# A change to a kernel

A Trainium2 kernel in Tile for eight cores. Each change is traced through the code before it is run; then its result is given, and at the end why.

## The inputs

From the reference program:

~~~python
kernel_name = 'mk_perceiver_d1_seqx_r2_6412f3'
~~~

The reference program's inputs, by name, type and shape, before any split over the cores:

~~~text
x: bfloat16 [1, 512, 1024]
ctx_512: bfloat16 [1, 8192, 256]
L0_xattn_Wq: bfloat16 [1024, 1024]
L0_xattn_Wkv_expand: bfloat16 [2048, 256]
L0_xattn_Wout: bfloat16 [1024, 1024]
L0_attn_w_gate: bfloat16 [5632, 1024]
L0_attn_norm_gate: bfloat16 [1024]
L0_attn_w_down: bfloat16 [1024, 2816]
L0_attn_norm_down: bfloat16 [2816]
L0_ffn_rms_weight: bfloat16 [1024]
L0_ffn_router_w: bfloat16 [1024, 8]
L0_ffn_w_gate: bfloat16 [8, 1024, 512]
L0_ffn_w_up: bfloat16 [8, 1024, 512]
L0_ffn_w_down: bfloat16 [8, 512, 1024]
L0_ffn_sw_gate: bfloat16 [1024, 512]
L0_ffn_sw_up: bfloat16 [1024, 512]
L0_ffn_sw_down: bfloat16 [512, 1024]
~~~

## The kernel

This version passes the check below. Parts that the changes do not touch are left out, as marked.

~~~python
from concourse import mybir
import concourse.bass as bass
from concourse.masks import make_identity
BF = mybir.dt.bfloat16
F32 = mybir.dt.float32
I32 = mybir.dt.int32
ALU = mybir.AluOpType
ACT = mybir.ActivationFunctionType
AX = mybir.AxisListType
G = [list(range(8))]
F16 = mybir.dt.float16
MAGIC = 1536.0
ALL = ("core_a", "core_b", "hbm")
CAP = 32
MAN = {mybir.EngineType.PE, mybir.EngineType.DVE, mybir.EngineType.Activation, mybir.EngineType.SP}
def input_shard_spec():
    return {
        "L0_xattn_Wq": (ALL, None),
        "L0_xattn_Wout": (ALL, None),
        "L0_attn_w_down": (None, ALL),
        "L0_attn_norm_down": (ALL,),
    }
def bcast(ap, p):
    return bass.AP(ap.tensor, ap.offset, [[0, p]] + [list(d) for d in ap.ap])
def kernel(tc, ins, outs):
    nc = tc.nc
    pid = nc.sync.partition_id()
    pid_a = nc.scalar.partition_id()
    V, A, T, PL = nc.vector, nc.scalar, nc.tensor, nc.gpsimd
    share = {
        "gn": ("gn", 1), "yb": ("gn", 1),
        "probs": ("R", 1), "yr": ("R", 1),
        "woT": ("W", 1), "xa": ("W", 1),
        "pT": ("J", 1), "zf": ("hn", 1), "maskf": ("z3", 1),
        "xT": ("A", 1), "qx": ("A", 1), "wab": ("WAB", 1), "wdab": ("WAB", 1), "swg": ("WAB", 1),
        "xt": ("xt", 1), "swd": ("xt", 1), "wqc": ("wqc", 1), "z2": ("wqc", 1), "junk": ("junk", 1), "x3": ("junk", 1), "er": ("A", 1), "sd": ("J", 1), "eb": ("gn", 1),
        "fe_g": ("eg", 1), "eg": ("eg", 1), "fe_u": ("eu", 1), "eu": ("eu", 1), "fe_d": ("ed", 1), "ed": ("ed", 1),
    }
    with tc.sbuf_pool(name="sb", bufs=1) as sb, tc.psum_pool(name="ps", bufs=1) as ps:
        def S(name, shape, dt=BF):
            tag, bufs = share.get(name, (name, 1))
            return sb.tile(shape, dt, name=name, tag=tag, bufs=bufs)
        def SB(name, shape, dt, tag, bufs=2):
            return sb.tile(shape, dt, name=name, tag=tag, bufs=bufs)
        def P(name, shape=None, dt=F32, tag="mm", bufs=5):
            return ps.tile(shape or [128, 512], dt, name=name, tag=tag, bufs=bufs)
        def PT(name, shape):
            return ps.tile(shape, BF, name=name, tag="tp", bufs=2)
        def exch(dst, src, pat, kind, stream=None):
            with tc.collective(replica_groups=G, shared_outs=[dst], sems=1, stream=stream) as cc:
                (r,) = cc.sems
                inc = cc.remote_dma_broadcast_einops(dst, src, remote_sem=r, **{kind: pat})
                cc.wait_inc(r, inc, acquire=[dst])
        def after(inst, dep):
            tc.add_manual_dep(
                inst.ins, dep.ins.name,
                mybir.DependencyInfo(mybir.DependencyClass.Sync, mybir.DependencyReason.DATA),
                reason="hold the load",
            )
        def load(out, in_, dep=None, eng=None):
            i = (eng or nc.sync).dma_start(out=out, in_=in_)
            if dep is not None:
                after(i, dep)
            return i
        lo, hi = slice(0, 64), slice(64, 128)
        halves = (lo, hi)
        region = tc.manual_schedule(engines=MAN)
        region.__enter__()
        zb = S("zb", [128, 512])
        V.memset(zb[:], 0.0)
        def warm(n):
            p = P("warm")
            for _ in range(n):
                T.matmul(p[:], lhsT=zb[:, :128], rhs=zb[:], start=True, stop=True)
        wq = S("wq", [128, 1024])
# ... lines 76 to 83 left out
        xt = S("xt", [128, 4, 1024])
# ... lines 85 to 92 left out
        gn = S("gn", [128, 6, 1024])
        wg_in = ins["L0_attn_w_gate"]
        def load_gn(h, part, dep=None):
            r0 = pid * 352 + 2816 * h
            if part == 0:
                load(gn[:, 3 * h : 3 * h + 2, :], wg_in[bass.ds(r0, 256), :].rearrange("(a p) f -> p a f", p=128), dep)
            else:
                load(gn[:96, 3 * h + 2, :], wg_in[bass.ds(r0 + 256, 96), :], dep)
        identf = S("identf", [128, 128], F32)
        make_identity(nc, identf[:])
        ident = S("ident", [128, 128])
# ... lines 104 to 108 left out
        phalf = S("phalf", [128, 4], F32)
        PL.memset(phalf[:], 0.5)
        def power(name, in_ap, n, e):
            o = S(name, [128, n], F32)
            PL.tensor_tensor(out=o[:], in0=in_ap, in1=e[:, :n], op=ALU.pow)
            return o
        def lnstats(name, src):
            st = S(name + "_st", [128, 12], F32)
            V.bn_stats(st[:, 0:6], src)
            V.tensor_copy(st[lo, 6:12], st[hi, 0:6])
            V.tensor_copy(st[hi, 6:12], st[lo, 0:6])
            mv = S(name + "_mv", [128, 2], F32)
            V.bn_aggr(mv[:], st[:])
            return mv
        def transpose_halves(name, src):
            pt = PT(name + "_p", [128, 4, 2, 64])
            for kk in range(4):
                T.transpose(pt[:, kk].rearrange("p h i -> p (h i)"), src[:, 128 * kk : 128 * kk + 128], ident[:])
            o = S(name, [128, 8, 64])
            V.tensor_copy(o[:].rearrange("p (h kk) i -> p kk h i", h=2), pt[:])
            return o
        zf = S("zf", [128, 128], F32)
        PL.memset(zf[:], 0.0)
        maskf = S("maskf", [128, 128], F32)
        PL.affine_select(out=maskf[:], in_=zf[:], pattern=[[-1, 128]], compare_op=ALU.is_ge, fill=-1e30, base=0, channel_multiplier=1)
        mask = S("mask", [128, 128])
        PL.tensor_copy(mask[:], maskf[:])
        onesf = S("onesf", [128, 128], F32)
        PL.memset(onesf[:], 1.0)
        ones = S("ones", [128, 128])
        PL.memset(ones[:], 1.0)
        trif = S("trif", [64, 64], F32)
        PL.affine_select(out=trif[:], in_=onesf[:64, :64], pattern=[[1, 64]], compare_op=ALU.is_gt, fill=0.0, base=0, channel_multiplier=-1)
        tri = S("tri", [64, 64])
        V.scalar_tensor_tensor(out=tri[:], in0=identf[:64, :64], scalar=-1000.0, in1=trif[:], op0=ALU.mult, op1=ALU.add)
        iota = S("iota", [128, CAP], F32)
        PL.iota(iota[:], pattern=[[1, CAP]], base=-1000, channel_multiplier=0, allow_small_or_imprecise_dtypes=True)
        mod16 = S("mod16", [128, 16], F32)
        V.tensor_reduce(out=mod16[:], in_=identf[:].rearrange("q (r p) -> q p r", p=16), axis=AX.X, op=ALU.add)
        mine8 = S("mine8", [128, 8], F32)
        V.tensor_reduce(out=mine8[:], in_=identf[:].rearrange("q (r p) -> q r p", p=16), axis=AX.X, op=ALU.add)
        div4 = S("div4", [64, 16], F32)
        V.tensor_reduce(out=div4[:], in_=identf[:64, :64].rearrange("q (j t) -> q j t", t=4), axis=AX.X, op=ALU.add)
        mod4 = S("mod4", [64, 4], F32)
        V.tensor_reduce(out=mod4[:], in_=identf[:64, :64].rearrange("q (j t) -> q t j", t=4), axis=AX.X, op=ALU.add)
        rep4 = S("rep4", [64, 128], F32)
        PL.tensor_copy(rep4[:].rearrange("i (r j) -> i r j", r=8), div4[:].unsqueeze(1).to_broadcast([64, 8, 16]))
        sel = S("sel", [128, 4, 64])
        PL.memset(sel[:], 0.0)
        for t in range(4):
            PL.tensor_copy(sel[:, t, t::4], mod16[:])
        rsx = S("rsx", [64, 8, 1], F32)
        rsq = S("rsq", [128, 4, 1], F32)
        ln1_st = S("ln1_st", [128, 12], F32)
        mv1 = S("mv1", [128, 2], F32)
        v1 = S("v1", [128, 1], F32)
        warm(7)
        junk = S("junk", [128, 512])
        wqm = S("wqm", [128, 1], F32)
        V.tensor_reduce(out=wqm[:], in_=wq[:], axis=AX.X, op=ALU.add)
        wqc = S("wqc", [128, 1024])
        got_q = V.tensor_scalar(wqc[:], wq[:], 1024.0, wqm[:], op0=ALU.mult, op1=ALU.subtract)
        for h in range(2):
            load(ngb[halves[h], :], bcast(ins["L0_attn_norm_gate"][512 * h : 512 * h + 512], 64), got_q)
        def evac2(dst, pt, n):
            i = V.tensor_copy(dst[:, : n // 2], pt[:, : n // 2])
            A.copy(dst[:, n // 2 :], pt[:, n // 2 :])
            return i
        U16 = mybir.dt.uint16
        ctxT = S("ctxT", [128, 2, 512])
# ... lines 179 to 195 left out
        def tr_ctx():
            pt = PT("ctxT_p", [128, 2, 512])
            for k in range(2):
                for a in range(4):
                    T.transpose(pt[:, k, 128 * a : 128 * a + 128], ctx[:, a, 128 * k : 128 * k + 128], ident[:])
            evac2(ctxT, pt, 2)
        marks = []
        def tr_rows(name, dst, src, full=False):
            pt = PT(name, [128, 8, 128])
            for k in range(8):
                T.transpose(pt[:, k, :], src[:, 128 * k : 128 * k + 128], ident[:])
            if full:
                V.tensor_copy(dst, pt[:])
            else:
                marks.append(evac2(dst, pt, 8))
        def tr_wkv():
            pt = PT("wkvT_p", [128, 2, 2, 128])
            for k in range(2):
                for j in range(2):
                    T.transpose(pt[:, k, j, :], wkv[:, j, 128 * k : 128 * k + 128], ident[:])
            V.tensor_copy(wkvT[:], pt[:])
        def tr_x(i):
            tr_rows(f"xT_p{i}", xT[:, i], xt[:, i, :], full=(i <= 1))
        def q_pe(i):
            st["q", i] = P(f"pq{i}", [128, 128])
            for k in range(8):
                T.matmul(st["q", i][:], lhsT=wqT[:, k, :], rhs=xT[:, i, k, :], start=(k == 0), stop=(k == 7))
        def q_ev(i):
            pq = st["q", i]
            return V.tensor_copy(qT[:, 128 * i : 128 * i + 128], pq[:])
        def s_pe(i):
            n = 128 * (i + 1)
            for h in range(2):
                hp = halves[h]
                if i > 0:
                    st["bank", h] = P(f"s{h}{i}")
                p_s = st["bank", h] if i > 0 else st["bank", h][:, 256:384]
                T.matmul(p_s[:, :n], lhsT=qT[hp, 128 * i : n], rhs=kT[hp, 0:n], start=True, stop=False)
                T.matmul(p_s[:, n - 128 : n], lhsT=ident[:], rhs=mask[:], start=False, stop=True)
                st["s", i, h] = p_s
        def mx(i):
            n = 128 * (i + 1)
            for h in range(2):
                c = 2 * i + h
                V.tensor_reduce(out=nmx[:, c : c + 1], in_=st["s", i, h][:, :n], axis=AX.X, op=ALU.max, negate=True)
            if i == 3:
                V.tensor_copy(rsq[lo], rsx[:, 0::2])
                V.tensor_copy(rsq[hi], rsx[:, 1::2])
            V.tensor_scalar_mul(nmb[:, 2 * i : 2 * i + 2], nmx[:, 2 * i : 2 * i + 2], rsq[:, i, :])
        def ex(i):
            n = 128 * (i + 1)
            for h in range(2):
                c = 2 * i + h
                A.activation(probs[:, h, i, :n], st["s", i, h][:, :n], ACT.Exp, bias=nmb[:, c : c + 1], scale=rsq[:, i, :], accum_out=ssum[:, c : c + 1])
        def rc(i):
            V.reciprocal(rsum[:, 2 * i : 2 * i + 2], ssum[:, 2 * i : 2 * i + 2])
            for h in range(2):
                c = 2 * i + h
                V.tensor_scalar(dia[:, c, :], ident[:], rsum[:, c : c + 1], None, op0=ALU.mult)
        def tp_pe(i):
            for h in range(2):
                c = 2 * i + h
                if h == 0 or i > 1:
                    bank = P(f"pt{h}{i}")
                p_t = bank if i > 1 else bank[:, 256 * h : 256 * h + 256]
                for j in range(i + 1):
                    T.matmul(p_t[:, 128 * j : 128 * j + 128], lhsT=probs[:, h, i, 128 * j : 128 * j + 128], rhs=dia[:, c, :], start=True, stop=True)
                st["t", i, h] = p_t
        def ev_p(i):
            n = 128 * (i + 1)
            if i > 0:
                A.copy(pT[:, 0, i, :n], st["t", i, 0][:, :n])
            else:
                V.tensor_copy(pT[:, 0, i, :n], st["t", i, 0][:, :n])
            A.copy(pT[:, 1, i, :n], st["t", i, 1][:, :n])
        def p_v(i):
            for j in range(i + 1):
                for h in range(2):
                    T.matmul(po[halves[h], 128 * i : 128 * i + 128], lhsT=vv[:, j, 64 * h : 64 * h + 64], rhs=pT[:, h, i, 128 * j : 128 * j + 128], start=(j == 0), stop=(j == i))
        def abs_and(i):
            p = 96 if i % 3 == 2 else 128
            V.tensor_scalar(wab[:p, i, :].bitcast(U16), gn[:p, i, :].bitcast(U16), 0x7FFF, None, op0=ALU.bitwise_and)
        def abs_pe(i):
            p = 96 if i % 3 == 2 else 128
            for c in range(2):
                T.matmul(pabs[:], lhsT=ones[:p, :], rhs=wab[:p, i, 512 * c : 512 * c + 512], start=(i == 0 and c == 0), stop=(i == 5 and c == 1))
# ... lines 282 to 376 left out
        at = S("at", [128, 8, 64])
# ... lines 378 to 384 left out
        wst = S("wst", [128, 1], F32)
        A.activation(junk[:, :512], pabs[:], ACT.Copy, accum_out=wst[:])
        wsta = S("wsta", [128, 8], F32)
        exch(wsta[:], wst[:], "R p f -> S p (R f)", "repeat")
        A.activation(dum[:], zb[:1, :1], ACT.Silu)
        def wmean(name, allsum, n):
            s = S(name + "_s", [128, 1], F32)
            V.tensor_reduce(out=s[:], in_=allsum, axis=AX.X, op=ALU.add)
            m = S(name + "_m", [128, 3], F32)
            V.tensor_scalar(m[:, 0:1], s[:], 1.0 / n, 1e-5, op0=ALU.mult, op1=ALU.max)
            V.reciprocal(m[:, 1:2], m[:, 0:1])
            V.tensor_scalar_mul(m[:, 2:3], m[:, 0:1], -1.0)
            return m
        def tern_clip(w, m):
            return V.tensor_scalar(w, w, m[:, 2:3], m[:, 0:1], op0=ALU.max, op1=ALU.min)
        def tern_round(w, m):
            return V.tensor_scalar(w, w, m[:, 1:2], 192.0, op0=ALU.mult, op1=ALU.add)
        gnA, gnB = gn[:, :, 0:512], gn[:, :, 512:1024]
        region.__exit__(None, None, None)
        region = tc.manual_schedule(engines=MAN | {mybir.EngineType.Pool})
        region.__enter__()
        x2 = S("x2", [128, 512], F32)
        py = P("py", tag="acc", bufs=1)
        T.matmul(py[:], lhsT=ident[:], rhs=xs[:], start=True, stop=False)
        for k in range(8):
            for h in range(2):
                mm = T.matmul(py[halves[h], :], lhsT=aT[:, k, :], rhs=woT[:, 4 * h : 4 * h + 4, k, :], start=False, stop=(k == 7))
                if k + h == 0:
                    got_aT = mm
        eg = S("eg", [128, 8, 512])
        load(eg[:], ins["L0_ffn_w_gate"][bass.ds(pid, 1)].rearrange("o (a p) f -> p (o a) f", p=128), got_aT)
        eu = S("eu", [128, 8, 512])
        load(eu[:], ins["L0_ffn_w_up"][bass.ds(pid, 1)].rearrange("o (a p) f -> p (o a) f", p=128), got_aT)
        ed = S("ed", [128, 4, 1024])
        edv = ins["L0_ffn_w_down"][bass.ds(pid, 1)].rearrange("o (a p) f -> p (o a) f", p=128)
        ql = S("ql", [128, 9, 64])
# ... lines 421 to 424 left out
        pwd = P("pwd", [128, 1])
        T.matmul(pwd[:], lhsT=onesf[:], rhs=wsd[:], start=True, stop=True)
        A.copy(qlf[:, 4:5], pwd[:])
        mv2 = lnstats("ln2", py[:])
        v2 = S("v2", [128, 1], F32)
        PL.tensor_scalar(v2[:], mv2[:, 1:2], 1.0 + 1e-8, 1e-13, op0=ALU.mult, op1=ALU.add)
        sq2 = power("sq2", v2[:], 1, phalf)
        fl2 = S("fl2", [128, 1], F32)
        PL.tensor_scalar(fl2[:], sq2[:], 1e-5, 0.0, op0=ALU.mult, op1=ALU.add)
        c2 = power("c2", v2[:], 1, mhalf)
        z2 = S("z2", [128, 512], F32)
        V.scalar_tensor_tensor(out=z2[:], in0=py[:], scalar=mv2[:, 0:1], in1=ngb[:], op0=ALU.subtract, op1=ALU.mult)
        A.copy(x2[:], py[:])
        am2 = S("am2", [128, 2], F32)
        V.tensor_reduce(out=am2[:, 0:1], in_=z2[:], axis=AX.X, op=ALU.max, apply_absolute_value=True)
        V.tensor_copy(am2[lo, 1:2], am2[hi, 0:1])
        V.tensor_copy(am2[hi, 1:2], am2[lo, 0:1])
        am2m = S("am2m", [128, 1], F32)
        V.tensor_max(am2m[:], am2[:, 0:1], am2[:, 1:2])
        a2 = S("a2", [128, 1], F32)
        V.tensor_scalar(a2[:], am2m[:], fl2[:], 1.0 / 127.0, op0=ALU.max, op1=ALU.mult)
        dq1 = S("dq1", [64, 4], F32)
        V.tensor_scalar(dq1[:], mod4[:], a2[:64], c2[:64], op0=ALU.mult, op1=ALU.mult)
        sc2 = S("sc2", [128, 1], F32)
        V.reciprocal(sc2[:], a2[:])
        wmg = wmean("wmg", wsta[:], 5632 * 1024)
        pdq = P("pdq", [128, 4])
        T.matmul(pdq[:], lhsT=rep4[:], rhs=dq1[:], start=True, stop=True)
        A.copy(qlf[:, 0:4], pdq[:])
        qn = S("qn", [128, 512], F16)
        V.tensor_scalar(qn[:], z2[:], sc2[:], MAGIC, op0=ALU.mult, op1=ALU.add)
        pqt = ps.tile([128, 4, 2, 64], F16, name="qnT_p", tag="tp", bufs=2)
        for kk in range(4):
            T.transpose(pqt[:, kk].rearrange("p h i -> p (h i)"), qn[:, 128 * kk : 128 * kk + 128], ident16[:])
        mkw = S("mkw", [128, 8], F32)
        tern_clip(gn[:, 0:3, 0:512], wmg)
        V.tensor_scalar_add(ql[:, 0:8, :].rearrange("p (h kk) i -> p kk h i", h=2), pqt[:], -MAGIC)
        qx = S("qx", [128, 9, 8, 64])
        qxf = qx[:, 8, :, 0:16].bitcast(F32)
        exch(qx[:].bitcast(F32), ql[:].bitcast(F32), "R p k t -> S p k R t", "repeat")
        warm(8)
        tern_clip(gn[:, 3:6, 0:512], wmg)
        got_b = tern_round(gnA, wmg)
        load(ed[:], edv, got_b)
        swg = S("swg", [128, 8, 512])
        load(swg[:], ins["L0_ffn_sw_gate"].rearrange("(a p) f -> p a f", p=128), got_b)
        swu = S("swu", [128, 8, 512])
        load(swu[:], ins["L0_ffn_sw_up"].rearrange("(a p) f -> p a f", p=128), got_b)
        V.tensor_scalar_mul(mkw[:], mine8[:], wmg[:, 0:1])
        tern_clip(gnB, wmg)
        tern_round(gnB, wmg)
        gT = S("gT", [128, 8, 2, 352])
        def gate_T(k):
            pt = PT(f"gT_p{k}", [128, 2, 352]) if k % 2 == 0 else P(f"gT_p{k}", [128, 2, 352], BF)
            for h in range(2):
                for j in range(3):
                    n = 128 if j < 2 else 96
                    T.transpose(pt[:, h, 128 * j : 128 * j + n], gn[:n, 3 * h + j, 128 * k : 128 * k + 128], ident[:n, :n])
            if k in (2, 4, 6):
                V.tensor_scalar_add(gT[:, k, :, :], pt[:], -192.0)
            else:
                A.activation(gT[:, k, :, :], pt[:], ACT.Copy, bias=-192.0)
        for k in range(8):
            gate_T(k)
        dqm = S("dqm", [128, 4, 8], F32)
        V.tensor_tensor(out=dqm[:], in0=qxf[:, :, 0:4].rearrange("p r t -> p t r"), in1=mkw[:].unsqueeze(1).to_broadcast([128, 4, 8]), op=ALU.mult)
        dqa = S("dqa", [128, 4], F32)
        V.tensor_reduce(out=dqa[:], in_=dqm[:], axis=AX.X, op=ALU.add)
        wmd = wmean("wmd", qxf[:, :, 4], 2816 * 1024)
        tern_clip(wdn[:], wmd)
        tern_round(wdn[:], wmd)
        hw = S("hw", [128, 4, 352], F32)
# ... lines 497 to 506 left out
        def down_T(j):
            n = 128 if j < 2 else 96
            pt = P(f"dT_p{j}", [128, 1024], BF)
            for a in range(8):
                T.transpose(pt[:n, 128 * a : 128 * a + 128], wdn[:, a, 128 * j : 128 * j + n], ident[:])
            if j == 1:
                V.tensor_scalar_add(dT[:n, j, :], pt[:n, :], -192.0)
            else:
                A.activation(dT[:n, j, :], pt[:n, :], ACT.Copy, bias=-192.0)
        def ffn1(t):
            pg = P(f"pg{t}", [128, 352])
            pu = P(f"pu{t}", [128, 352])
            for k in range(8):
                l = qx[:, k, :, :].rearrange("p r t -> p (r t)")[:, t::4]
                mm = T.matmul(pg[:], lhsT=l, rhs=gT[:, k, 0, :], start=(k == 0), stop=(k == 7))
                if k == 0:
                    marks.append(mm)
                T.matmul(pu[:], lhsT=l, rhs=gT[:, k, 1, :], start=(k == 0), stop=(k == 7))
            return pg, pu
        def post1_a(t, pg, pu):
            sg = SB(f"sg{t}", [128, 352], F32, "sg")
            A.activation(sg[:], pg[:], ACT.Silu, scale=dqa[:, t : t + 1])
            hh = SB(f"hh{t}", [128, 352], F32, "hh")
            V.scalar_tensor_tensor(out=hh[:], in0=pu[:], scalar=dqa[:, t : t + 1], in1=sg[:], op0=ALU.mult, op1=ALU.mult)
            st["hh", t] = hh
        def post1_b(t):
            hh = st["hh", t]
            jk = SB(f"jk{t}", [128, 352], BF, "jk")
            A.activation(jk[:], hh[:], ACT.Square, accum_out=fst[:, t, 0:1])
            V.tensor_mul(hw[:, t, :], hh[:], ndb[:])
            V.tensor_reduce(out=fst[:, t, 1:2], in_=hw[:, t, :], axis=AX.X, op=ALU.max, apply_absolute_value=True)
        def post1(t, pg, pu):
            post1_a(t, pg, pu)
            post1_b(t)
        def send_stats(t0, t1):
            exch(fsa[:, t0:t1], fst[:, t0:t1], "R p t f -> S p t R f", "repeat")
        def stats_a(t0, t1):
            n = t1 - t0
            ssq = S(f"ssq{t0}", [128, n], F32)
            V.tensor_reduce(out=ssq[:], in_=fsa[:, t0:t1, :, 0], axis=AX.X, op=ALU.add)
            v3 = S(f"v3{t0}", [128, n], F32)
            V.tensor_scalar(v3[:], ssq[:], 1.0 / 2816, 1e-8, op0=ALU.mult, op1=ALU.add)
            st["r3", t0] = power(f"r3{t0}", v3[:], n, mhalf)
            st["v3", t0] = v3
            amx = S(f"amx{t0}", [128, n], F32)
            V.tensor_reduce(out=amx[:], in_=fsa[:, t0:t1, :, 1], axis=AX.X, op=ALU.max)
            st["amx", t0] = amx
        def stats_b(t0, t1):
            n = t1 - t0
            v3, r3, amx = st["v3", t0], st["r3", t0], st["amx", t0]
            sq3 = S(f"sq3{t0}", [128, n], F32)
            V.scalar_tensor_tensor(out=sq3[:], in0=v3[:], scalar=1e-5 / 127.0, in1=r3[:], op0=ALU.mult, op1=ALU.mult)
            a3 = S(f"a3{t0}", [128, n], F32)
            V.scalar_tensor_tensor(out=a3[:], in0=amx[:], scalar=1.0 / 127.0, in1=sq3[:], op0=ALU.mult, op1=ALU.max)
            V.reciprocal(s3[:, t0:t1], a3[:])
            V.scalar_tensor_tensor(out=dq3[:, t0:t1], in0=a3[:], scalar=wmd[:, 0:1], in1=r3[:], op0=ALU.mult, op1=ALU.mult)
        def quant(t):
            return V.tensor_scalar(hq[:, t, :], hw[:, t, :], s3[:, t : t + 1], MAGIC, op0=ALU.mult, op1=ALU.add)
        def tr_h(t):
            pt = ps.tile([128, 3, 128], F16, name=f"hq_p{t}", tag="tp", bufs=2)
            for j in range(3):
                n = 128 if j < 2 else 96
                T.transpose(pt[:n, j, :], hq[:, t, 128 * j : 128 * j + n], ident16[:])
            st["h", t] = pt
        def ev_h(t):
            pt = st["h", t]
            V.tensor_scalar_add(hqT[:, t, 0:2, :], pt[:, 0:2, :], -MAGIC)
            A.activation(hqT[:96, t, 2, :], pt[:96, 2, :], ACT.Copy, bias=-MAGIC)
        def ffn2_pe(t):
            for hf in range(2):
                pd = P(f"pd{t}{hf}")
                for j in range(3):
                    n = 128 if j < 2 else 96
                    T.matmul(pd[:], lhsT=hqT[:n, t, j, :], rhs=dT[:n, j, 512 * hf : 512 * hf + 512], start=(j == 0), stop=(j == 2))
                st["d", t, hf] = pd
        def ffn2_ev(t):
            A.mul(yb[:, t, 0:512], st["d", t, 0][:], dq3[:, t : t + 1])
            V.tensor_scalar_mul(yb[:, t, 512:1024], st["d", t, 1][:], dq3[:, t : t + 1])
        def send_y(cc, t0, t1):
            r = cc.sems[t0 // 2]
            inc = cc.remote_dma_broadcast_einops(yr[:, t0:t1], yb[:, t0:t1], remote_sem=r, rearrange="R (S p) t f -> S (R p) t f")
            cc.wait_inc(r, inc, acquire=[yr[:, t0:t1]])
        p0 = ffn1(0)
        post1(0, *p0)
# ... lines 591 to 605 left out
        down_T(1)
        pz = P("pz", tag="acc", bufs=1)
        T.matmul(pz[:], lhsT=identf[:], rhs=x2[:], start=True, stop=False)
        tr_h(0)
        ev_h(0)
        tr_h(1)
        ev_h(1)
        ffn2_pe(0)
        stats_a(2, 4)
        ffn2_ev(0)
        stats_b(2, 4)
        ffn2_pe(1)
        quant(2)
        quant(3)
        ffn2_ev(1)
        with tc.collective(replica_groups=G, shared_outs=[yr[:, 0:2], yr[:, 2:4]], sems=2) as cc:
            send_y(cc, 0, 2)
            tr_h(2)
            ev_h(2)
            tr_h(3)
            ev_h(3)
            ffn2_pe(2)
            ffn2_ev(2)
            ffn2_pe(3)
            ffn2_ev(3)
            send_y(cc, 2, 4)
        x3 = S("x3", [128, 512], F32)
        for t in range(4):
            for h in range(2):
                T.matmul(pz[halves[h], :], lhsT=sel[:, t, :], rhs=yr[:, t, 512 * h : 512 * h + 512], start=False, stop=(t == 3))
        warm(4)
        mv3 = lnstats("ln3", pz[:])
        v4 = S("v4", [128, 1], F32)
        PL.tensor_scalar(v4[:], mv3[:, 1:2], 1.0 + 1e-6, 1e-11, op0=ALU.mult, op1=ALU.add)
        c3 = power("c3", v4[:], 1, mhalf)
        z3 = S("z3", [128, 512])
        V.scalar_tensor_tensor(out=z3[:], in0=pz[:], scalar=mv3[:, 0:1], in1=rwb[:], op0=ALU.subtract, op1=ALU.mult)
        got_x3 = A.copy(x3[:], pz[:])
        swd = S("swd", [128, 4, 1024])
        load(swd[:], ins["L0_ffn_sw_down"].rearrange("(a p) f -> p a f", p=128), got_x3)
        hT = transpose_halves("hT", z3)
        hn = S("hn", [128, 512])
        V.tensor_scalar_mul(hn[:], z3[:], c3[:])
        plg = P("plg", [128, 8])
        for k in range(8):
            for h in range(2):
                T.matmul(plg[halves[h], :], lhsT=hT[:, k, :], rhs=rtw[:, k, :], start=(k == 0), stop=(k == 7))
        l8 = S("l8", [128, 8], F32)
        V.max(l8[:], plg[:])
        mk = S("mk", [128, 8])
        V.tensor_scalar(mk[:], plg[:], l8[:, 1:2], None, op0=ALU.is_ge)
        rk = P("rk", [128, 8])
        for h in range(2):
            T.matmul(rk[halves[h], :], lhsT=tri[:], rhs=mk[:64, :], start=True, stop=True)
        pm_ = S("pmat", [128, 8, CAP])
        V.tensor_tensor(
            out=pm_[:],
            in0=iota[:].unsqueeze(1).to_broadcast([128, 8, CAP]),
            in1=rk[:].unsqueeze(2).to_broadcast([128, 8, CAP]),
            op=ALU.is_equal,
        )
        sd = S("sd", [128, 8, 8, CAP])
        for kp in range(4):
            pdsp = P(f"pdsp{kp}", [128, 2, 8, CAP])
            for kk in range(2):
                k = 2 * kp + kk
                h, c = k // 4, k % 4
                T.matmul(pdsp[:, kk], lhsT=hn[halves[h], 128 * c : 128 * c + 128], rhs=pm_[halves[h], :, :], start=True, stop=True)
            o = sd[:, :, 2 * kp : 2 * kp + 2, :].rearrange("p e k s -> p k e s")
            if kp % 2 == 0:
                V.tensor_copy(o, pdsp[:])
            else:
                A.copy(o, pdsp[:])
        rd = S("rd", [128, 8, 8, CAP])
        exch(rd[:], sd[:], "R p S k s -> S p R k s", "rearrange")
        def gu_pe(name, wg, wu):
            p = P(name)
            for k in range(8):
                T.matmul(p[lo, :], lhsT=hT[:, k, :], rhs=wg[:, k, :], start=(k == 0), stop=(k == 7))
                T.matmul(p[hi, :], lhsT=hT[:, k, :], rhs=wu[:, k, :], start=(k == 0), stop=(k == 7))
            return p
        def gu_act(name, p):
            g = SB(name + "g", [64, 512], F32, "lgu_g", 1)
            A.activation(g[:], p[lo, :], ACT.Silu, scale=c3[:64])
            hh = SB(name + "h", [64, 512], BF, "lgu_h", 1)
            V.scalar_tensor_tensor(out=hh[:], in0=p[hi, :], scalar=c3[64:128], in1=g[:], op0=ALU.mult, op1=ALU.mult)
            return hh
        def down_tr(name, hh):
            pt = PT(name + "_p", [128, 4, 64])
            for f in range(4):
                T.transpose(pt[:, f, :], hh[:, 128 * f : 128 * f + 128], ident[:64, :64])
            hhT = SB(name + "T", [128, 4, 64], BF, name + "T", 1)
            V.tensor_copy(hhT[:], pt[:])
            return hhT
        psh = gu_pe("psh", swg, swu)
        dl = S("dl", [128, 1], F32)
        V.tensor_scalar(dl[:], l8[:, 0:1], l8[:, 1:2], c3[:], op0=ALU.subtract, op1=ALU.mult)
        th = S("th", [128, 1], F32)
        A.activation(th[:], dl[:], ACT.Tanh, scale=0.5)
        w1 = S("w1", [128, 1], F32)
        V.tensor_scalar(w1[:], th[:], 0.5, 0.5, op0=ALU.mult, op1=ALU.add)
        w2 = S("w2", [128, 1], F32)
        V.tensor_scalar(w2[:], th[:], -0.5, 0.5, op0=ALU.mult, op1=ALU.add)
        wa = S("wa", [128, 8], F32)
        V.tensor_scalar(wa[:], plg[:], l8[:, 0:1], w1[:], op0=ALU.is_equal, op1=ALU.mult)
        wb = S("wb", [128, 8], F32)
        V.tensor_scalar(wb[:], plg[:], l8[:, 1:2], w2[:], op0=ALU.is_equal, op1=ALU.mult)
        V.tensor_add(wa[:], wa[:], wb[:])
        pw = S("pw", [64, 8, CAP])
        V.tensor_tensor(out=pw[:], in0=pm_[:64], in1=wa[:64].unsqueeze(2).to_broadcast([64, 8, CAP]), op=ALU.mult)
        wov = S("wov", [128, 8], F32)
        V.scalar_tensor_tensor(out=wov[:], in0=rk[:], scalar=CAP - 1000.5, in1=wa[:], op0=ALU.is_gt, op1=ALU.mult)
        ovc = S("ovc", [64, 1], F32)
        V.tensor_reduce(out=ovc[:], in_=wov[:64], axis=AX.X, op=ALU.max)
        V.tensor_scalar(ovc[:], ovc[:], 0.0, None, op0=ALU.is_gt)
        shh = gu_act("psh", psh)
        he = S("he", [128, 4, 8 * CAP])
        for f in range(4):
            pe_ = P(f"pe{f}", [128, 2, 8 * CAP])
            for k in range(8):
                T.matmul(pe_[:, 0, :], lhsT=eg[:, k, 128 * f : 128 * f + 128], rhs=rd[:, :, k, :], start=(k == 0), stop=(k == 7))
            for k in range(8):
                T.matmul(pe_[:, 1, :], lhsT=eu[:, k, 128 * f : 128 * f + 128], rhs=rd[:, :, k, :], start=(k == 0), stop=(k == 7))
            sg = SB(f"esg{f}", [128, 8 * CAP], BF, "esg")
            A.activation(sg[:], pe_[:, 0, :], ACT.Silu)
            V.tensor_mul(he[:, f, :], pe_[:, 1, :], sg[:])
            if f == 1:
                ptw = PT("ptw", [128, 2, 64])
                for a in range(2):
                    T.transpose(ptw[:, a, :], pw[:].rearrange("p e s -> p (e s)")[:, a::2], ident[:64, :64])
                pwT = S("pwT", [128, 2, 64])
                V.tensor_copy(pwT[:], ptw[:])
                shhT = down_tr("psd", shh)
                pov = P("pov", [1, 1])
                T.matmul(pov[:], lhsT=ovc[:], rhs=onesf[:64, 0:1], start=True, stop=True)
                ovi = S("ovi", [1, 1], I32)
                V.tensor_copy(ovi[:], pov[:])
        eb = S("eb", [128, 2, 2, 512])
        er = S("er", [128, 2, 2, 512])
        with tc.collective(replica_groups=G, shared_outs=[er[:, 0], er[:, 1]], sems=2) as cc:
            for hf in range(2):
                cs = slice(512 * hf, 512 * hf + 512)
                for a in range(2):
                    pd = P(f"md{a}{hf}")
                    for f in range(4):
                        T.matmul(pd[:], lhsT=he[:, f, a::2], rhs=ed[:, f, cs], start=(f == 0), stop=(f == 3))
                    if a == 0:
                        A.copy(eb[:, hf, a, :], pd[:])
                    else:
                        V.tensor_copy(eb[:, hf, a, :], pd[:])
                r = cc.sems[hf]
                inc = cc.remote_dma_broadcast_einops(er[:, hf], eb[:, hf], remote_sem=r, rearrange="R (S p) a d -> S (R p) a d")
                cc.wait_inc(r, inc, acquire=[er[:, hf]])
        pc = [P("pc0", tag="acc", bufs=1), P("pc1")]
        for f in range(4):
            for h in range(2):
                T.matmul(pc[h][halves[h], :], lhsT=shhT[:, f, :], rhs=swd[:, f, 512 * h : 512 * h + 512], start=(f == 0), stop=False)
        n_over = nc.values_load(ovi[:1, :1], min_val=0, max_val=64)
        with tc.If(n_over > 0, name="over"):
            with tc.For_i(0, 8, name="over_e") as e:
                feg = S("fe_g", [128, 8, 512])
                load(feg[:], ins["L0_ffn_w_gate"][bass.ds(e, 1)].rearrange("o (a p) f -> p (o a) f", p=128))
                feu = S("fe_u", [128, 8, 512])
                load(feu[:], ins["L0_ffn_w_up"][bass.ds(e, 1)].rearrange("o (a p) f -> p (o a) f", p=128))
                fed = S("fe_d", [128, 4, 1024])
                load(fed[:], ins["L0_ffn_w_down"][bass.ds(e, 1)].rearrange("o (a p) f -> p (o a) f", p=128))
                fh = gu_act("fgu", gu_pe("fgu", feg, feu))
                fhT = down_tr("fdn", fh)
                pf = P("fdn")
                for f in range(4):
                    for h in range(2):
                        T.matmul(pf[halves[h], :], lhsT=fhT[:, f, :], rhs=fed[:, f, 512 * h : 512 * h + 512], start=(f == 0), stop=(f == 3))
                wcol = S("wcol", [128, 1], F32)
                V.tensor_copy(wcol[:], wov[:, bass.ds(e, 1)])
                V.scalar_tensor_tensor(out=x3[:], in0=pf[:], scalar=wcol[:], in1=x3[:], op0=ALU.mult, op1=ALU.add)
        xo = S("xo", [128, 512])
        xa = S("xa", [128, 8, 512])
        with tc.collective(replica_groups=G, shared_outs=[xa[lo], xa[hi]], sems=2) as cc:
            for h in range(2):
                for a in range(2):
                    T.matmul(pc[h][halves[h], :], lhsT=pwT[:, a, :], rhs=er[:, h, a, :], start=False, stop=(a == 1))
                V.tensor_add(xo[halves[h]], pc[h][halves[h]], x3[halves[h]])
                r = cc.sems[h]
                inc = cc.remote_dma_broadcast_einops(xa[halves[h]], xo[halves[h]], remote_sem=r, repeat="R p f -> S p R f")
                cc.wait_inc(r, inc, acquire=[xa[halves[h]]])
        for h in range(2):
            load(outs[0][0][:, 512 * h : 512 * h + 512].rearrange("(r p) f -> p r f", p=64), xa[halves[h]], eng=nc.sync if h == 0 else nc.scalar)
        region.__exit__(None, None, None)
~~~

## The check

Each version is built for the chip and then run in the instruction-level simulator with its race detector on. The run must end, and the outputs must be finite and agree with the reference within bounds. A version can fail by a data race, a semaphore race, a deadlock, NaN or inf, wrong values, a read of memory that it has not written, or a refusal by the build. The simulator fills memory that was never written with NaN and refuses most reads of bytes that still belong to an earlier tile. Tile gives a tile its slot at its first write; tiles of one tag take their slots in the order in which the code first writes them, while other ready work may be reordered; a deadlock over slots is found when the kernel is built.

## Change 1, to the kernel above

~~~diff
--- before.py
+++ after.py
@@ -33,8 +33,8 @@
         "woT": ("W", 1), "xa": ("W", 1),
         "pT": ("J", 1), "zf": ("hn", 1), "maskf": ("z3", 1),
         "xT": ("A", 1), "qx": ("A", 1), "wab": ("WAB", 1), "wdab": ("WAB", 1), "swg": ("WAB", 1),
-        "xt": ("xt", 1), "swd": ("xt", 1), "wqc": ("wqc", 1), "z2": ("wqc", 1), "junk": ("junk", 1), "x3": ("junk", 1), "er": ("A", 1), "sd": ("J", 1), "eb": ("gn", 1),
-        "fe_g": ("eg", 1), "eg": ("eg", 1), "fe_u": ("eu", 1), "eu": ("eu", 1), "fe_d": ("ed", 1), "ed": ("ed", 1),
+        "xt": ("xt", 1), "swd": ("xt", 1), "wqc": ("wqc", 1), "z2": ("wqc", 1), "junk": ("junk", 1), "x3": ("junk", 1), "er0": ("A", 1), "er1": ("wqc", 1), "er2": ("wq", 1), "xa0": ("W", 1), "xa1": ("A", 1), "xa2": ("eu", 1), "sd": ("J", 1), "eb0": ("R", 1), "eb1": ("lgu_g", 1), "eb2": ("esgx", 1),
+        "fe_g": ("W", 1), "eg": ("eg", 1), "fe_u": ("R", 1), "eu": ("eu", 1), "fe_d": ("gn", 1), "ed": ("ed", 1),
     }
     with tc.sbuf_pool(name="sb", bufs=1) as sb, tc.psum_pool(name="ps", bufs=1) as ps:
         def S(name, shape, dt=BF):
@@ -140,23 +140,9 @@
         trif = S("trif", [64, 64], F32)
         PL.affine_select(out=trif[:], in_=onesf[:64, :64], pattern=[[1, 64]], compare_op=ALU.is_gt, fill=0.0, base=0, channel_multiplier=-1)
         tri = S("tri", [64, 64])
-        V.scalar_tensor_tensor(out=tri[:], in0=identf[:64, :64], scalar=-1000.0, in1=trif[:], op0=ALU.mult, op1=ALU.add)
         iota = S("iota", [128, CAP], F32)
         PL.iota(iota[:], pattern=[[1, CAP]], base=-1000, channel_multiplier=0, allow_small_or_imprecise_dtypes=True)
-        mod16 = S("mod16", [128, 16], F32)
-        V.tensor_reduce(out=mod16[:], in_=identf[:].rearrange("q (r p) -> q p r", p=16), axis=AX.X, op=ALU.add)
-        mine8 = S("mine8", [128, 8], F32)
-        V.tensor_reduce(out=mine8[:], in_=identf[:].rearrange("q (r p) -> q r p", p=16), axis=AX.X, op=ALU.add)
-        div4 = S("div4", [64, 16], F32)
-        V.tensor_reduce(out=div4[:], in_=identf[:64, :64].rearrange("q (j t) -> q j t", t=4), axis=AX.X, op=ALU.add)
-        mod4 = S("mod4", [64, 4], F32)
-        V.tensor_reduce(out=mod4[:], in_=identf[:64, :64].rearrange("q (j t) -> q t j", t=4), axis=AX.X, op=ALU.add)
-        rep4 = S("rep4", [64, 128], F32)
-        PL.tensor_copy(rep4[:].rearrange("i (r j) -> i r j", r=8), div4[:].unsqueeze(1).to_broadcast([64, 8, 16]))
         sel = S("sel", [128, 4, 64])
-        PL.memset(sel[:], 0.0)
-        for t in range(4):
-            PL.tensor_copy(sel[:, t, t::4], mod16[:])
         rsx = S("rsx", [64, 8, 1], F32)
         rsq = S("rsq", [128, 4, 1], F32)
         ln1_st = S("ln1_st", [128, 12], F32)
@@ -399,6 +385,20 @@
             return V.tensor_scalar(w, w, m[:, 2:3], m[:, 0:1], op0=ALU.max, op1=ALU.min)
         def tern_round(w, m):
             return V.tensor_scalar(w, w, m[:, 1:2], 192.0, op0=ALU.mult, op1=ALU.add)
+        V.scalar_tensor_tensor(out=tri[:], in0=identf[:64, :64], scalar=-1000.0, in1=trif[:], op0=ALU.mult, op1=ALU.add)
+        mod16 = S("mod16", [128, 16], F32)
+        V.tensor_reduce(out=mod16[:], in_=identf[:].rearrange("q (r p) -> q p r", p=16), axis=AX.X, op=ALU.add)
+        mine8 = S("mine8", [128, 8], F32)
+        V.tensor_reduce(out=mine8[:], in_=identf[:].rearrange("q (r p) -> q r p", p=16), axis=AX.X, op=ALU.add)
+        div4 = S("div4", [64, 16], F32)
+        V.tensor_reduce(out=div4[:], in_=identf[:64, :64].rearrange("q (j t) -> q j t", t=4), axis=AX.X, op=ALU.add)
+        mod4 = S("mod4", [64, 4], F32)
+        V.tensor_reduce(out=mod4[:], in_=identf[:64, :64].rearrange("q (j t) -> q t j", t=4), axis=AX.X, op=ALU.add)
+        rep4 = S("rep4", [64, 128], F32)
+        PL.tensor_copy(rep4[:].rearrange("i (r j) -> i r j", r=8), div4[:].unsqueeze(1).to_broadcast([64, 8, 16]))
+        PL.memset(sel[:], 0.0)
+        for t in range(4):
+            PL.tensor_copy(sel[:, t, t::4], mod16[:])
         gnA, gnB = gn[:, :, 0:512], gn[:, :, 512:1024]
         region.__exit__(None, None, None)
         region = tc.manual_schedule(engines=MAN | {mybir.EngineType.Pool})
@@ -447,7 +447,6 @@
         V.tensor_scalar(dq1[:], mod4[:], a2[:64], c2[:64], op0=ALU.mult, op1=ALU.mult)
         sc2 = S("sc2", [128, 1], F32)
         V.reciprocal(sc2[:], a2[:])
-        wmg = wmean("wmg", wsta[:], 5632 * 1024)
         pdq = P("pdq", [128, 4])
         T.matmul(pdq[:], lhsT=rep4[:], rhs=dq1[:], start=True, stop=True)
         A.copy(qlf[:, 0:4], pdq[:])
@@ -456,14 +455,14 @@
         pqt = ps.tile([128, 4, 2, 64], F16, name="qnT_p", tag="tp", bufs=2)
         for kk in range(4):
             T.transpose(pqt[:, kk].rearrange("p h i -> p (h i)"), qn[:, 128 * kk : 128 * kk + 128], ident16[:])
+        wmg = wmean("wmg", wsta[:], 5632 * 1024)
         mkw = S("mkw", [128, 8], F32)
-        tern_clip(gn[:, 0:3, 0:512], wmg)
         V.tensor_scalar_add(ql[:, 0:8, :].rearrange("p (h kk) i -> p kk h i", h=2), pqt[:], -MAGIC)
         qx = S("qx", [128, 9, 8, 64])
         qxf = qx[:, 8, :, 0:16].bitcast(F32)
         exch(qx[:].bitcast(F32), ql[:].bitcast(F32), "R p k t -> S p k R t", "repeat")
         warm(8)
-        tern_clip(gn[:, 3:6, 0:512], wmg)
+        tern_clip(gnA, wmg)
         got_b = tern_round(gnA, wmg)
         load(ed[:], edv, got_b)
         swg = S("swg", [128, 8, 512])
@@ -572,8 +571,8 @@
             pt = st["h", t]
             V.tensor_scalar_add(hqT[:, t, 0:2, :], pt[:, 0:2, :], -MAGIC)
             A.activation(hqT[:96, t, 2, :], pt[:96, 2, :], ACT.Copy, bias=-MAGIC)
-        def ffn2_pe(t):
-            for hf in range(2):
+        def ffn2_pe(t, *hfs):
+            for hf in hfs or range(2):
                 pd = P(f"pd{t}{hf}")
                 for j in range(3):
                     n = 128 if j < 2 else 96
@@ -612,18 +611,19 @@
         ev_h(1)
         ffn2_pe(0)
         stats_a(2, 4)
-        ffn2_ev(0)
         stats_b(2, 4)
-        ffn2_pe(1)
         quant(2)
         quant(3)
+        ffn2_ev(0)
+        ffn2_pe(1, 0)
+        tr_h(2)
+        ffn2_pe(1, 1)
+        tr_h(3)
+        ev_h(2)
+        ev_h(3)
         ffn2_ev(1)
         with tc.collective(replica_groups=G, shared_outs=[yr[:, 0:2], yr[:, 2:4]], sems=2) as cc:
             send_y(cc, 0, 2)
-            tr_h(2)
-            ev_h(2)
-            tr_h(3)
-            ev_h(3)
             ffn2_pe(2)
             ffn2_ev(2)
             ffn2_pe(3)
@@ -633,7 +633,7 @@
         for t in range(4):
             for h in range(2):
                 T.matmul(pz[halves[h], :], lhsT=sel[:, t, :], rhs=yr[:, t, 512 * h : 512 * h + 512], start=False, stop=(t == 3))
-        warm(4)
+        warm(5)
         mv3 = lnstats("ln3", pz[:])
         v4 = S("v4", [128, 1], F32)
         PL.tensor_scalar(v4[:], mv3[:, 1:2], 1.0 + 1e-6, 1e-11, op0=ALU.mult, op1=ALU.add)
@@ -646,17 +646,19 @@
         hT = transpose_halves("hT", z3)
         hn = S("hn", [128, 512])
         V.tensor_scalar_mul(hn[:], z3[:], c3[:])
-        plg = P("plg", [128, 8])
+        plg = P("plg", [128, 8], tag="tp", bufs=2)
         for k in range(8):
             for h in range(2):
                 T.matmul(plg[halves[h], :], lhsT=hT[:, k, :], rhs=rtw[:, k, :], start=(k == 0), stop=(k == 7))
+        warm(1)
         l8 = S("l8", [128, 8], F32)
         V.max(l8[:], plg[:])
         mk = S("mk", [128, 8])
         V.tensor_scalar(mk[:], plg[:], l8[:, 1:2], None, op0=ALU.is_ge)
-        rk = P("rk", [128, 8])
+        rk = P("rk", [128, 8], tag="tp", bufs=2)
         for h in range(2):
             T.matmul(rk[halves[h], :], lhsT=tri[:], rhs=mk[:64, :], start=True, stop=True)
+        warm(1)
         pm_ = S("pmat", [128, 8, CAP])
         V.tensor_tensor(
             out=pm_[:],
@@ -664,6 +666,10 @@
             in1=rk[:].unsqueeze(2).to_broadcast([128, 8, CAP]),
             op=ALU.is_equal,
         )
+        ovs = S("ovs", [64, 8], F32)
+        V.scalar_tensor_tensor(out=ovs[:], in0=rk[:64], scalar=CAP - 1000.5, in1=mk[:64], op0=ALU.is_gt, op1=ALU.mult)
+        ovc = S("ovc", [64, 1], F32)
+        V.tensor_reduce(out=ovc[:], in_=ovs[:], axis=AX.X, op=ALU.max)
         sd = S("sd", [128, 8, 8, CAP])
         for kp in range(4):
             pdsp = P(f"pdsp{kp}", [128, 2, 8, CAP])
@@ -676,6 +682,10 @@
                 V.tensor_copy(o, pdsp[:])
             else:
                 A.copy(o, pdsp[:])
+        pov = P("pov", [1, 1])
+        T.matmul(pov[:], lhsT=ovc[:], rhs=onesf[:64, 0:1], start=True, stop=True)
+        ovi = S("ovi", [1, 1], I32)
+        V.tensor_copy(ovi[:], pov[:])
         rd = S("rd", [128, 8, 8, CAP])
         exch(rd[:], sd[:], "R p S k s -> S p R k s", "rearrange")
         def gu_pe(name, wg, wu):
@@ -687,7 +697,7 @@
         def gu_act(name, p):
             g = SB(name + "g", [64, 512], F32, "lgu_g", 1)
             A.activation(g[:], p[lo, :], ACT.Silu, scale=c3[:64])
-            hh = SB(name + "h", [64, 512], BF, "lgu_h", 1)
+            hh = SB(name + "h", [64, 512], BF, "lgu_h" if name == "psh" else "hn", 1)
             V.scalar_tensor_tensor(out=hh[:], in0=p[hi, :], scalar=c3[64:128], in1=g[:], op0=ALU.mult, op1=ALU.mult)
             return hh
         def down_tr(name, hh):
@@ -715,51 +725,7 @@
         V.tensor_tensor(out=pw[:], in0=pm_[:64], in1=wa[:64].unsqueeze(2).to_broadcast([64, 8, CAP]), op=ALU.mult)
         wov = S("wov", [128, 8], F32)
         V.scalar_tensor_tensor(out=wov[:], in0=rk[:], scalar=CAP - 1000.5, in1=wa[:], op0=ALU.is_gt, op1=ALU.mult)
-        ovc = S("ovc", [64, 1], F32)
-        V.tensor_reduce(out=ovc[:], in_=wov[:64], axis=AX.X, op=ALU.max)
-        V.tensor_scalar(ovc[:], ovc[:], 0.0, None, op0=ALU.is_gt)
         shh = gu_act("psh", psh)
-        he = S("he", [128, 4, 8 * CAP])
-        for f in range(4):
-            pe_ = P(f"pe{f}", [128, 2, 8 * CAP])
-            for k in range(8):
-                T.matmul(pe_[:, 0, :], lhsT=eg[:, k, 128 * f : 128 * f + 128], rhs=rd[:, :, k, :], start=(k == 0), stop=(k == 7))
-            for k in range(8):
-                T.matmul(pe_[:, 1, :], lhsT=eu[:, k, 128 * f : 128 * f + 128], rhs=rd[:, :, k, :], start=(k == 0), stop=(k == 7))
-            sg = SB(f"esg{f}", [128, 8 * CAP], BF, "esg")
-            A.activation(sg[:], pe_[:, 0, :], ACT.Silu)
-            V.tensor_mul(he[:, f, :], pe_[:, 1, :], sg[:])
-            if f == 1:
-                ptw = PT("ptw", [128, 2, 64])
-                for a in range(2):
-                    T.transpose(ptw[:, a, :], pw[:].rearrange("p e s -> p (e s)")[:, a::2], ident[:64, :64])
-                pwT = S("pwT", [128, 2, 64])
-                V.tensor_copy(pwT[:], ptw[:])
-                shhT = down_tr("psd", shh)
-                pov = P("pov", [1, 1])
-                T.matmul(pov[:], lhsT=ovc[:], rhs=onesf[:64, 0:1], start=True, stop=True)
-                ovi = S("ovi", [1, 1], I32)
-                V.tensor_copy(ovi[:], pov[:])
-        eb = S("eb", [128, 2, 2, 512])
-        er = S("er", [128, 2, 2, 512])
-        with tc.collective(replica_groups=G, shared_outs=[er[:, 0], er[:, 1]], sems=2) as cc:
-            for hf in range(2):
-                cs = slice(512 * hf, 512 * hf + 512)
-                for a in range(2):
-                    pd = P(f"md{a}{hf}")
-                    for f in range(4):
-                        T.matmul(pd[:], lhsT=he[:, f, a::2], rhs=ed[:, f, cs], start=(f == 0), stop=(f == 3))
-                    if a == 0:
-                        A.copy(eb[:, hf, a, :], pd[:])
-                    else:
-                        V.tensor_copy(eb[:, hf, a, :], pd[:])
-                r = cc.sems[hf]
-                inc = cc.remote_dma_broadcast_einops(er[:, hf], eb[:, hf], remote_sem=r, rearrange="R (S p) a d -> S (R p) a d")
-                cc.wait_inc(r, inc, acquire=[er[:, hf]])
-        pc = [P("pc0", tag="acc", bufs=1), P("pc1")]
-        for f in range(4):
-            for h in range(2):
-                T.matmul(pc[h][halves[h], :], lhsT=shhT[:, f, :], rhs=swd[:, f, 512 * h : 512 * h + 512], start=(f == 0), stop=False)
         n_over = nc.values_load(ovi[:1, :1], min_val=0, max_val=64)
         with tc.If(n_over > 0, name="over"):
             with tc.For_i(0, 8, name="over_e") as e:
@@ -778,16 +744,62 @@
                 wcol = S("wcol", [128, 1], F32)
                 V.tensor_copy(wcol[:], wov[:, bass.ds(e, 1)])
                 V.scalar_tensor_tensor(out=x3[:], in0=pf[:], scalar=wcol[:], in1=x3[:], op0=ALU.mult, op1=ALU.add)
-        xo = S("xo", [128, 512])
-        xa = S("xa", [128, 8, 512])
-        with tc.collective(replica_groups=G, shared_outs=[xa[lo], xa[hi]], sems=2) as cc:
-            for h in range(2):
+        he = S("he", [128, 4, 8 * CAP])
+        for f in range(4):
+            pe_ = P(f"pe{f}", [128, 2, 8 * CAP])
+            for k in range(8):
+                T.matmul(pe_[:, 0, :], lhsT=eg[:, k, 128 * f : 128 * f + 128], rhs=rd[:, :, k, :], start=(k == 0), stop=(k == 7))
+            for k in range(8):
+                T.matmul(pe_[:, 1, :], lhsT=eu[:, k, 128 * f : 128 * f + 128], rhs=rd[:, :, k, :], start=(k == 0), stop=(k == 7))
+            sg = SB(f"esg{f}", [128, 8 * CAP], BF, "esg")
+            A.activation(sg[:], pe_[:, 0, :], ACT.Silu)
+            V.tensor_mul(he[:, f, :], pe_[:, 1, :], sg[:])
+            if f == 1:
+                ptw = PT("ptw", [128, 2, 64])
                 for a in range(2):
-                    T.matmul(pc[h][halves[h], :], lhsT=pwT[:, a, :], rhs=er[:, h, a, :], start=False, stop=(a == 1))
-                V.tensor_add(xo[halves[h]], pc[h][halves[h]], x3[halves[h]])
-                r = cc.sems[h]
-                inc = cc.remote_dma_broadcast_einops(xa[halves[h]], xo[halves[h]], remote_sem=r, repeat="R p f -> S p R f")
-                cc.wait_inc(r, inc, acquire=[xa[halves[h]]])
-        for h in range(2):
-            load(outs[0][0][:, 512 * h : 512 * h + 512].rearrange("(r p) f -> p r f", p=64), xa[halves[h]], eng=nc.sync if h == 0 else nc.scalar)
+                    T.transpose(ptw[:, a, :], pw[:].rearrange("p e s -> p (e s)")[:, a::2], ident[:64, :64])
+                pwT = S("pwT", [128, 2, 64])
+                V.tensor_copy(pwT[:], ptw[:])
+                shhT = down_tr("psd", shh)
+        pieces = ((0, 512), (512, 256), (768, 256))
+        eb = [S(f"eb{i}", [128, 2, n]) for i, (_, n) in enumerate(pieces)]
+        er = [S(f"er{i}", [128, 2, n]) for i, (_, n) in enumerate(pieces)]
+        pc = [P("pc0", tag="acc", bufs=1), P("pc1"), P("pc2")]
+        def where(i):
+            c, n = pieces[i]
+            return halves[c // 512], slice(c % 512, c % 512 + n)
+        def sh_down(i):
+            hp, cs = where(i)
+            c, n = pieces[i]
+            for f in range(4):
+                T.matmul(pc[i][hp, :n], lhsT=shhT[:, f, :], rhs=swd[:, f, c : c + n], start=(f == 0), stop=False)
+        sh_down(0)
+        with tc.collective(replica_groups=G, shared_outs=[e[:] for e in er], sems=3) as cc:
+            for i, (c, n) in enumerate(pieces):
+                for a in range(2):
+                    pd = P(f"md{a}{i}")
+                    for f in range(4):
+                        T.matmul(pd[:, :n], lhsT=he[:, f, a::2], rhs=ed[:, f, c : c + n], start=(f == 0), stop=(f == 3))
+                    if a == 0:
+                        A.copy(eb[i][:, a, :], pd[:, :n])
+                    else:
+                        V.tensor_copy(eb[i][:, a, :], pd[:, :n])
+                r = cc.sems[i]
+                inc = cc.remote_dma_broadcast_einops(er[i][:], eb[i][:], remote_sem=r, rearrange="R (S p) a d -> S (R p) a d")
+                cc.wait_inc(r, inc, acquire=[er[i][:]])
+        sh_down(1)
+        sh_down(2)
+        xo = [S(f"xo{i}", [64, n]) for i, (_, n) in enumerate(pieces)]
+        xa = [S(f"xa{i}", [64, 8, n]) for i, (_, n) in enumerate(pieces)]
+        with tc.collective(replica_groups=G, shared_outs=[x[:] for x in xa], sems=3) as cc:
+            for i, (c, n) in enumerate(pieces):
+                hp, cs = where(i)
+                for a in range(2):
+                    T.matmul(pc[i][hp, :n], lhsT=pwT[:, a, :], rhs=er[i][:, a, :], start=False, stop=(a == 1))
+                V.tensor_add(xo[i][:], pc[i][hp, :n], x3[hp, cs])
+                r = cc.sems[i]
+                inc = cc.remote_dma_broadcast_einops(xa[i][:], xo[i][:], remote_sem=r, repeat="R p f -> S p R f")
+                cc.wait_inc(r, inc, acquire=[xa[i][:]])
+        for i, (c, n) in enumerate(pieces):
+            load(outs[0][0][:, c : c + n].rearrange("(r p) f -> p r f", p=64), xa[i][:], eng=nc.scalar if i == 1 else nc.sync)
         region.__exit__(None, None, None)
~~~

### Trace

1. The hunks in order.
   - Tags: `er0`/`xa1` on A, `er1` on wqc, `er2` on wq, `xa0`/`fe_g` on W, `xa2` on eu, `eb0`/`fe_u` on R, `eb1` on lgu_g, `eb2` on a new esgx, `fe_d` on gn.
   - The constant setup (`tri`, `mod16`, `mine8`, `div4`, `mod4`, `rep4`, the `sel` fill) moves to the end of the first region.
   - `wmg` moves behind `qn`; the two clips of gnA become one.
   - `ffn2_pe` takes halves; `tr_h`/`ev_h` of 2 and 3 move ahead of the y collective.
   - Warm counts change; `plg` and `rk` go to tag tp.
   - `ovs`, `ovc`, `pov` and `ovi` are computed before `rd`.
   - `fgu`'s `hh` goes to tag hn.
   - The overflow `If` moves before the expert matmuls.
   - eb/er/xo/xa are split into pieces of 512, 256 and 256 columns, with three semaphores and a third accumulator `pc2`.

2. Moved constants. `tri` is read by the `rk` matmul, `mod4` by `dq1`, `rep4` by `pdq`, `mine8` by `mkw`, and `sel` by the `pz` matmuls. All of these stand in the second region, after the new place. `identf` and `trif` are written earlier and have tags of their own. Lines 282 to 376 are left out, and no printed line reads these names earlier.

3. `wmg` and gnA. The first users of `wmg` are now `tern_clip(gnA, wmg)`, `tern_round(gnA, wmg)` and `mkw`, all after its definition. `gn[:, 0:3]` and `gn[:, 3:6]` together are exactly `gnA`'s six rows, so the values are unchanged. `wmean` waits for `wsta` on the Vector engine, after `qn` instead of before it; the `wsta` exchange depends on nothing in between.

4. FFN reorder. `for hf in hfs or range(2)`: `ffn2_pe(1, 0)` gives `hfs=(0,)`, a non-empty tuple, so hf=0; `ffn2_pe(1, 1)` gives hf=1. `st["d",1,0]` and `st["d",1,1]` both exist before `ffn2_ev(1)`. Tag tp: hq_p0 and hq_p1 are evacuated by `ev_h(0)` and `ev_h(1)`, so hq_p2 and hq_p3 take the two slots and `ev_h(2)`, `ev_h(3)` free them. From `ffn2_pe(0)` until `ev_h(2)`, tag mm holds at most pd00, pd01, pd10 and pd11, four of five. `quant(2)` and `quant(3)` follow `stats_b(2, 4)` and precede `tr_h(2)`. Nothing here reads early.

5. Tag tp around the router. Order of first writes: hT_p, `plg`, `rk`, fdn_p (inside the `If`), ptw, psd_p. hT_p is freed by the copy into `hT`. `plg` is last read by `wb`, `rk` by `wov`; could fdn_p meet both slots held? Both readers stand before `tc.If`, and no other tp tile is written between `rk` and `wov`. Two slots suffice. Totals are 5 + 2 + 1 = 8 banks.

6. Overflow count. `ovs` = (rk > 31.5 − 1000 + 0) × mk, since CAP − 1000.5 = −968.5. A selected token holds rank − 1000, so rank ≥ 32 gives 1; an unselected one has mk = 0. The maximum gives 0 or 1, the old test `ovc > 0` up to underflow of a weight. `rk` is the only PSUM input; `mk` is in SBUF at partition 0. `pov` sums 64 rows, within `max_val=64`. `ovi` is written before `values_load`.

7. The `If` before the expert work. It must not destroy `eg`, `eu` or `ed`, which are now read afterwards. `fe_g` takes W, whose `woT` was last read by `py`. `fe_u` takes R, whose `yr` was last read by the `pz` matmuls. `fe_d` takes gn, whose `yb` was sent in the y collective. Sizes: `fe_g` and `fe_u` are 8×512×2 = 8192 B; W holds woT of at least that by its slices, R holds yr at 8192 B, and gn holds 12288 B against 8192 B. `shh` must survive: it keeps tag lgu_h, while `fgu`'s `hh` is on hn, whose `hn` was last read by the pdsp matmuls. The g tile of `psh` is consumed by `shh` before the branch. `wov`, `x3` and `c3` are all written before it. The memory of the experts stays intact.

8. Expert send. md tiles: six with tag mm, each evacuated before reuse. `pc0` takes acc after `pz`'s readers (`mv3`, `z3`, `x3`); `pc1` and `pc2` are first written by `sh_down(1)` and `sh_down(2)`, after all md tiles. Pieces: i=0 gives (lo, 0:512), i=1 gives c=512, (hi, 0:256), i=2 gives c=768, (hi, 256:512). `pc[i][hp, :n]` is started by f=0 in its own bank, so no `start` clears another group's bits. `er[i]` slots: A (qx, dead after `ffn1` and the `qxf` readers), wqc (z2, dead after `qn`), wq (dead after `wqc`). eb1 at 1024 B fits lgu_g at 2048 B. Space grows by about 1 KiB for esgx and a little for `ovs`.

9. Final sum. i=0: `pwT × er0` into pc0, add `x3[lo, 0:512]`; i=1: `x3[hi, 0:256]`; i=2: `x3[hi, 256:512]`. `xo[i]` starts at partition 0 while both inputs of i=1 and 2 start at 64, one in PSUM, one in SBUF; shifts between halves are already made by `st[lo, 6:12]` from `st[hi, 0:6]`. The output columns c : c + n cover 0 to 1023 once.

10. `xa1` against `er0`: both have tag A with one slot. `shared_outs=[x[:] for x in xa]` opens the collective before `T.matmul(pc[0]..., rhs=er[0][:, a, :])` reads er0. Could opening wait on a release that comes only inside? The release of er0 needs the two i=0 matmuls. Those need er0's arrival, `pwT`, and `sh_down(0)`; none needs an xa tile. Across cores, er0's arrival needs peers' eb0 sends, which precede every xa wait. So the data graph has no cycle: er0 arrives, the matmul reads it, slot A frees, xa1 is open, sends proceed. A cycle would need the opening to block the Tensor queue itself; no printed line shows that. Nor can a peer write xa1 early if the opening is tied to the slot's release. The risk remains with how the opening is ordered. `xa0` (W) and `xa2` (eu, last read by the pe matmuls) have no such overlap.

11. Semaphores. Each piece has its own `cc.sems[i]`, one send and one wait each: indices 0 to 2 with `sems=3`. `rd`'s exchange finishes its own wait before the branch in code order.

12. Weighing. No certain fault was found. The riskiest point is `xa1` taking er0's slot; a slot cycle there is closed by the i=0 matmul being free of any xa dependence. The second is the early overflow loop, closed by its new tags avoiding eg, eu and ed. A pass is forecast, with a slot deadlock as the main alternative.

Verdict before the run: it passes the check (chance of passing: 66 in 100).

### Result

The version passed the check.

## Why change 1 passed

A near version deadlocked:

~~~text
concourse.bass_interp.DeadlockException: Deadlock detected!
Tile fguh_1155 (needed by I-1117, BassTileConditionalBlock from kernel.py::730) is waiting for a slot of tag 'lgu_h' of pool 'sb' (bufs=1); all of that tag's slots are held by pshh_1101.
If the tiles on a line above must be live at the same time, raise bufs= for their tag or give some of them another tag.
Core 0, ins I-1178, InstMatmult from kernel.py::751 deadlocked waiting for instruction I-1117, BassTileConditionalBlock from kernel.py::730 to start in instruction I-1178
Core 0, ins I-1178, InstMatmult from kernel.py::751 deadlocked waiting for instruction I-1165, InstMatmult from kernel.py::743 to start in instruction I-1178
[cut]
~~~

From that version to this one:

~~~diff
--- before.py
+++ after.py
@@ -698,5 +698,5 @@
             g = SB(name + "g", [64, 512], F32, "lgu_g", 1)
             A.activation(g[:], p[lo, :], ACT.Silu, scale=c3[:64])
-            hh = SB(name + "h", [64, 512], BF, "lgu_h", 1)
+            hh = SB(name + "h", [64, 512], BF, "lgu_h" if name == "psh" else "hn", 1)
             V.scalar_tensor_tensor(out=hh[:], in0=p[hi, :], scalar=c3[64:128], in1=g[:], op0=ALU.mult, op1=ALU.mult)
             return hh
~~~

The place most likely to break is the overflow block, which now stands before the expert matmuls. `shh` is written before `tc.If`, but its last reader, `down_tr("psd", shh)`, runs only at `f == 1` of the `he` loop, after it. The block therefore must not need the slot that `shh` holds. The line that ensures this is `"lgu_h" if name == "psh" else "hn"`.

Without it, `fguh_1155` needed the single slot of `lgu_h`, "held by pshh_1101". Conditional block I-1117 could not start without that slot. The slot's release needs the psd transposes behind the block on the Tensor engine, where the message shows matmul I-1178 waiting for I-1117. The transposes' part in the cycle is likely; the printed message is cut before it names them.

In this version the tile takes tag `hn`. Tile `hn` was last read by the `pdsp` matmuls, before the branch, and both tiles are 512 BF elements, 1024 B per partition. In the unchanged kernel one `lgu_h` slot was enough, because `shhT = down_tr("psd", shh)` stood ahead of the `If`.

The deciding rule is in the message: a block starts only when the slots for the tiles first written in it are free. A single-slot tag held by a tile whose last reader stands behind the block, on an engine that keeps code order, cannot be freed for it.

On a chip. No chip run of this version is shown, and a pass in the simulator leaves that open.

The trace in hindsight. The forecast was right. Step 7 decided it: `shh` keeps `lgu_h`, the loop's `hh` goes to `hn`, and `hn` is already dead. It did not spell out that `down_tr("psd", shh)` follows the branch.

Step 8, "Space grows by about 1 KiB for esgx and a little for `ovs`", is false: the xo tiles go from 1024 B to 1024 + 512 + 512 = 2048 B, a further 1 KiB. Step 11, "`rd`'s exchange finishes its own wait before the branch", is false: `cc.wait_inc` only declares the count, and the later readers of `rd`, the `pe_` matmuls after the branch, wait for it.

Step 10's question about opening the collective while `er0` holds tag A rested on a guess; the pass settles it for the build and the simulator. Step 8's "wq (dead after `wqc`)" rested partly on left-out lines.

To carry over. When a conditional block is moved ahead of other work, list each single-slot tag in which it first writes a tile and check that the tile holding that slot has its last reader before the block. A helper shared by both paths may need a different tag for each.
